# A change to a kernel

A Trainium2 kernel in raw Bass. Each change is traced through the code before it is run; then its result is given, and at the end why.

## The inputs

From the reference program:

~~~python
kernel_name = 'mk_flamingo_gated_d1_seqx_r4_3ae2ac'
~~~

The reference program's inputs, by name, type and shape:

~~~text
x: float32 [8, 512, 256]
ctx_1024: float32 [8, 512, 256]
g_xattn: float32 [1]
g_ffn: float32 [1]
L0_xattn_Wq: float32 [256, 256]
L0_xattn_bq: float32 [256]
L0_xattn_Wk: float32 [256, 256]
L0_xattn_bk: float32 [256]
L0_xattn_Wv: float32 [256, 256]
L0_xattn_bv: float32 [256]
L0_xattn_Wo: float32 [256, 256]
L0_xattn_bo: float32 [256]
L0_ffn_clip_x: float32 [1]
L0_ffn_clip_down: float32 [1]
L0_ffn_w_gate: float32 [704, 256]
L0_ffn_w_up: float32 [704, 256]
L0_ffn_w_down: float32 [256, 704]
~~~

## The kernel

This version passes the check below. Parts that the changes do not touch are left out, as marked.

~~~python
from contextlib import ExitStack
import concourse.bass as bass
from concourse import mybir
F32 = mybir.dt.float32
BF16 = mybir.dt.bfloat16
ALU = mybir.AluOpType
ACT = mybir.ActivationFunctionType
AX = mybir.AxisListType
RMAX = bass.bass_isa.ReduceOp.max
P = 128
B, S, D, H = 8, 512, 256, 16
DK = D // H
NC = S // P
DC = D // P
CT = B * P
BANK = 512
I = 704
IC = (I + P - 1) // P
IL = I - (IC - 1) * P
# ... lines 20 to 23 left out
K_PARTS = (0, 0, 1, 1, 2, 2, 0, 1)
Q_PARTS = (0, 1, 0, 1, 0, 1, 2, 2)
K_WRITTEN = (0, 1, 2, 3, 4)
Q_WRITTEN = (0, 1, 2, 3, 6)
WRITES = len(K_WRITTEN)
K_COPIED = ((5, 4, 1), (6, 0, 1), (7, 2, 1))
Q_COPIED = ((4, 0, 2), (7, 6, 1))
def bcast_rows(vec, n):
    return vec.rearrange("(a n) -> a n", a=1).to_broadcast([P, n])
def add_identity(pool, tile, value, done):
    pool.memset(tile, 0.0).then_inc(done, 1)
    pool.wait_ge(done, 1)
    pool.affine_select(out=tile, in_=tile, compare_op=ALU.not_equal, fill=value, base=0,
                       pattern=[[-1, P]], channel_multiplier=1).then_inc(done, 1)
class Chain:
    def __init__(self, eng, sem):
        self.eng, self.sem, self.n = eng, sem, 0
    def __call__(self, ins):
        self.n += 1
        ins.then_inc(self.sem, 1)
        self.eng.wait_ge(self.sem, self.n)
# ... lines 45 to 88 stand in the diff
        bk_s = sb("bk_s", [P, DC])
        stats = sb("stats", [P, B, 6])
# ... lines 91 to 111 stand in the diff
        UN = 8
        GROUPS = 2 * DC
        START = ((4,), (5,), (6,), (7, 8), (9, 10), (11, 12), (13, 14), (15,))
        def group(c, g):
            return (g // DC, g % DC) if c == 0 else (g % 2, g // 2)
        def turns(c, i):
            if c == 0:
# ... lines 119 to 125 stand in the diff
        with nc.Block() as block:
            @block.sync
            def _(sp):
                def load_ctx(c):
                    sp.dma_start(cb[:, c % 2], c_v[c]).then_inc(c_loaded[c % 2], 16)
# ... lines 131 to 143 stand in the diff
                    sp.dma_start(wrow[:, i * IC:i * IC + IC - 1, :],
# ... lines 145 to 152 stand in the diff
                        load_ctx(c + 2)
                        load_x(c + 2)
                    for g in range(GROUPS):
                        m, dc = group(c, g)
                        u = c * GROUPS + g
                        sp.wait_ge(s["part2_ready"], 2 * (u + 1))
                        sp.wait_ge(s["part3_ready"], 2 * (u + 1))
                        stack, plan, written = ((k_stack, K_PARTS, K_WRITTEN), (q_stack, Q_PARTS, Q_WRITTEN))[m]
                        h0 = dc * (H // DC)
# ... lines 162 to 187 stand in the diff
                    c, w = k // TR, k % TR
                    if w < TR // 2:
                        src = cb
# ... lines 191 to 202 left out
                    dc, bg = w % (TR // 2) // 2, w % 2
                    for j in range(4):
                        last = nc.tensor.transpose(psT[:, k % 2, j * P:(j + 1) * P],
                                                   src[:, c % 2, bg * 4 + j, dc * P:(dc + 1) * P], ident[:])
                    last.then_inc(s["transposed"], 1)
                def project(c, i):
# ... lines 209 to 215 stand in the diff
                        pe.wait_ge(s[copied], (c + 1) * TR // 2)
                    if u >= PSLOTS:
                        pe.wait_ge(s["rest_ready"], u - PSLOTS + 1)
                    for kc in range(DC):
                        last = nc.tensor.matmul(psP[:, u % PSLOTS, :], w_p[:, kc, dc * P:(dc + 1) * P],
# ... lines 221 to 226 stand in the diff
                        pe.wait_ge(s["id_b"], 2)
                    if t >= 2:
                        pe.wait_ge(s["w_stored"], t - 1)
                    else:
                        pe.wait_ge(s["x_copied"], NC * TR // 2)
                    rows = P if t % IC < IC - 1 else IL
# ... lines 233 to 240 left out
                    last.then_inc(s["w_turned"], 1)
                pe.wait_ge(s["id_f"], 2)
                for k in range(TR // 2):
                    turn(k)
                for c in range(NC):
                    for i in range(UN):
                        project(c, i)
                        for k in turns(c, i):
# ... lines 249 to 260 stand in the diff
                def root_of(c):
                    act.wait_ge(s["var_ready"], c + 1)
# ... lines 263 to 270 stand in the diff
                    rows = P if t % IC < IC - 1 else IL
                    if t < 2 * IC:
                        nc.scalar.activation(
                            wT[:, t // IC, :, (t % IC) * P:(t % IC) * P + rows],
                            psT[:, t % 2, :].bitcast(BF16)[:, 0:2 * P].rearrange("p (c n) -> p c n", n=P)[:, :, 0:rows],
                            ACT.Copy).then_inc(s["w_stored"], 1)
                    else:
                        nc.scalar.activation(wd_T[0:rows, t - 2 * IC, :], psT[0:rows, t % 2, :].bitcast(BF16)[:, 0:D],
                                             ACT.Copy).then_inc(s["w_stored"], 1)
                def second_part(u):
                    g, n = u // 2, u % 2
# ... lines 282 to 295 stand in the diff
                        (m, dc), n = group(c, i // 2), i % 2
                        u = c * UN + i
                        g = u // 2
                        bias = (bk_s, bq_s)[m]
                        act.wait_ge(s["projected"], u + 1)
                        if g >= GB and n == 0:
                            act.wait_ge(stacked[g % GB], 16 * WRITES * (g // GB))
                        nc.scalar.activation(parts[:, g % GB, 0, n * BANK:(n + 1) * BANK], psP[:, u % PSLOTS, :],
# ... lines 304 to 310 stand in the diff
                                copy_ctx(k)
# ... lines 312 to 321 stand in the diff
                def variance(c):
                    xc = xb[:, c % 2]
                    dve.wait_ge(x_loaded[c % 2], 16 * (c // 2 + 1))
                    for b in range(B):
                        last = nc.vector.bn_stats(stats[:, b, :], xc[:, b, :])
                    step(last)
                    for b in range(B):
                        last = nc.vector.bn_aggr(mv[:, b, :], stats[:, b, :])
                    step(last)
                    nc.vector.tensor_scalar(ve[:], mv[:, :, 1], EPS, None, ALU.add).then_inc(s["var_ready"], 1)
                def normalise(c):
# ... lines 333 to 343 left out
                def copy_x(k):
                    c, w = k // TR, k % TR - TR // 2
                    if c >= 2 and w == 0:
                        dve.wait_ge(s["projected"], (c - 1) * UN)
# ... lines 348 to 353 stand in the diff
                    regions = [(wrow[:, i * IC:i * IC + IC - 1, :], wrq[:, i * IC:i * IC + IC - 1, :],
                                i * IC, P, IC - 1) for i in range(2)]
                    regions += [(wrow[0:IL, i * IC + IC - 1:(i + 1) * IC, :], wrq[0:IL, i * IC + IC - 1:(i + 1) * IC, :],
# ... lines 357 to 384 left out
                dve.wait_ge(s["b_loaded"], 16 * 2 * DC)
                for c in range(NC):
                    for i in range(UN):
# ... lines 388 to 391 left out
                        if u >= UB:
                            dve.wait_ge(s["part3_ready"], u - UB + 1)
                        nc.vector.scalar_tensor_tensor(
# ... lines 395 to 434 stand in the diff
                def copy_rows(stack, dst, src, n):
                    sp.dma_start(stack[:, :, dst * DK:(dst + n) * DK, :].rearrange("c h d x -> (c h) (d x)"),
                                 stack[:, :, src * DK:(src + n) * DK, :].rearrange("c h d x -> (c h) (d x)")
                                 ).then_inc(rows_copied, 16)
# ... lines 439 to 538 stand in the diff
def attend(nc, sem, k_stack, q_stack, out_parts, ffn_small, x_first, keep):
    vpad, shift, ks, qs, out_s = keep["vpad"], keep["shift"], keep["ks"], keep["qs"], keep["out_s"]
    k_loaded, q_loaded, stored = keep["k_loaded"], keep["q_loaded"], keep["stored"]
    HB = B // 2
    STEPS = NC * H
    ALL = NC * STEPS
    LAG = 20
    SLAG = 17
    RING = 22
    PAIRS = H // 2
    QP = P // 2
# ... lines 550 to 557 stand in the diff
        e = sb("e", [P, RING // 2, QP, 2, B, 2])
        pair_sums = sb("pair_sums", [P, QP, PAIRS, 2])
        summed = sb("summed", [P, P])
        recip = sb("recip", [P, 2, P])
        minus, zero_w = keep["minus"], keep["zero_w"]
        ps = [es.enter_context(nc.psum_tensor(f"ps_att{i}", [P, BANK], F32)) for i in range(2)]
        recip_v = es.enter_context(nc.psum_tensor("recip_v", [P, BANK], F32))
        acc = es.enter_context(nc.psum_tensor("acc", [P, 4 * BANK], F32))
        (scored, exped, sum_done, recip_ready, recip_copied, pool_scaled, dve_scaled, multiplied,
         gathered) = (sem(n) for n in ("scored", "exped", "sum_done", "recip_ready",
# ... lines 568 to 571 left out
        def by_pairs(vec, n):
            return vec.rearrange("p (q a i) -> p q a i", a=1, i=2).to_broadcast([P, QP, n, 2])
        with nc.Block() as block:
            @block.sync
# ... lines 576 to 583 stand in the diff
                        nxt = (i + KRING) % STEPS
                        sp.dma_start(ks[:, nxt % KRING, :], k_stack[nxt // H, nxt % H]
                                     ).then_inc(k_loaded[nxt % KRING], 16)
                        if not last and i >= STEPS - H:
# ... lines 588 to 596 stand in the diff
                chunk(NC - 1, False, True)
                wo, bo, *scalars = ffn_small
                sp.dma_start(keep["wo_s"][:], wo.rearrange("(c p) n -> p c n", p=P)).then_inc(keep["small_loaded"], 16)
                sp.dma_start(keep["bo_s"][:], bcast_rows(bo, D)).then_inc(keep["small_loaded"], 16)
                for j, g in enumerate(scalars):
                    sp.dma_start(keep["gates"][:, j:j + 1], bcast_rows(g, 1)).then_inc(keep["small_loaded"], 16)
                sp.wait_ge(scored, 2 * ALL)
                sp.dma_start(keep["x_first"], x_first).then_inc(keep["x_loaded"][0], 16)
                for c in range(NC - 1):
                    sp.wait_ge(stored, 16 * B * (c + 1))
# ... lines 607 to 609 left out
            def _(pe):
                def scores(qc, i, half, waited):
                    kc, h = i // H, i % H
# ... lines 613 to 620 left out
                    for j in range(HB):
                        b = half * HB + j
                        last = nc.tensor.matmul(ps[half][:, j * P:(j + 1) * P], ks[:, i % KRING, b * P:(b + 1) * P],
                                                qs[:, h, b * P:(b + 1) * P], start=False, stop=j == HB - 1,
                                                skip_group_check=True)
# ... lines 626 to 665 left out
            def _(act):
                def gather(done):
                    act.wait_ge(multiplied, done)
                    nc.scalar.activation(out_s[:], acc[:], ACT.Copy).then_inc(gathered, 1)
                def chunk(qc, first):
                    for i in range(STEPS):
                        if not (first and i < RING):
                            act.wait_ge(multiplied, qc * STEPS + (i - RING + 1))
                        for half in range(2):
                            act.wait_ge(scored, qc * (2 * STEPS) + (2 * i + half + 1))
                            nc.scalar.activation(
                                e_at(qc * STEPS + i, half * HB, (half + 1) * HB).rearrange("p q b i -> p b q i"),
# ... lines 678 to 683 stand in the diff
                    chunk(qc, False)
                act.wait_ge(stored, (NC - 1) * 16 * B)
                gather(ALL)
            @block.gpsimd
            def _(pool):
                def chunk(qc, ending):
                    for i in range(STEPS):
                        kc = i // H
# ... lines 692 to 701 left out
            def _(dve):
                def scale(g, ending=False):
                    kc = g % STEPS // H
# ... lines 705 to 744 left out
def ffn(nc, sem, x, out_parts, out, keep):
    wT, wd_T, w_scale, wd_row = keep["wT"], keep["wd_T"], keep["w_scale"], keep["wd_row"]
# ... lines 747 to 750 left out
    PAIRS = B // 2
    with ExitStack() as es:
        def sb(name, shape, dt=F32):
            return es.enter_context(nc.sbuf_tensor(name, shape, dt))
# ... lines 755 to 774 left out
        with ExitStack() as e1:
            def sb1(name, shape, dt=F32):
                return e1.enter_context(nc.sbuf_tensor(name, shape, dt))
# ... lines 778 to 789 left out
                def _(sp):
                    for c in range(NC):
                        if c:
                            sp.dma_start(x2[:, c * B:(c + 1) * B, :], x_v[c]).then_inc(x_loaded[c], 16)
                        else:
                            store_sums(sp, out_parts[NC - 1:NC], keep["out_s"], keep["stored"])
                        if c == 1:
                            sp.wait_ge(keep["stored"], 16 * B * NC)
                            sp.dma_start(oT[:, NC - 1], out_parts[NC - 1].rearrange("(m p) b q -> p m (b q)", p=P)
                                         ).then_inc(keep["o_loaded"][NC - 1], 16)
# ... lines 800 to 834 left out
                    def root_of(c):
                        act.wait_ge(s["var_ready"], c + 1)
                        t = slice(c * B, (c + 1) * B)
                        nc.scalar.activation(root[:, t], ve[:, t], ACT.Sqrt).then_inc(s["root_ready"], 1)
# ... lines 839 to 867 left out
                    def variance(c):
                        for t in range(c * B, (c + 1) * B):
                            ins = nc.vector.bn_aggr(mv[:, t, :], stats[:, t, :])
                        step(ins)
                        t = slice(c * B, (c + 1) * B)
                        nc.vector.tensor_scalar(ve[:, t], mv[:, t, 1], EPS, None, ALU.add).then_inc(s["var_ready"], 1)
# ... lines 874 to 917 left out
        GB, UB, SB = 2, 4, 5
# ... lines 919 to 1062 left out
        with ExitStack() as e3:
# ... lines 1064 to 1066 left out
            with nc.Block() as block:
                @block.scalar
                def _(act):
                    def rounds(n):
                        nc.scalar.activation(hs[:, n], hs[:, n], ACT.Copy, scale=h_scale[:, 2:3], bias=MAGIC
                                             ).then_inc(s["h_rounded"], 1)
                    for n in range(NB):
                        rounds(n)
                        act.wait_ge(s["h_rounded"], n + 1)
                        if n >= 2:
                            act.wait_ge(s["down_ready"], n - 1)
                        nc.scalar.activation(hq[:, n % 2, DVE_H:IC], hs[:, n, DVE_H:IC], ACT.Copy, bias=-MAGIC
                                             ).then_inc(s["hq_act"], 1)
# ... lines 1080 to 1114 left out
                def _(pe):
                    for n in range(NB):
                        pe.wait_ge(s["hq_ready"], n + 1)
                        if n >= 4:
                            pe.wait_ge(s["down_used"], 2 * (n - 3))
                        for t in range(TB):
                            for j in range(IC):
                                rows = P if j < IC - 1 else IL
                                last = nc.tensor.matmul(psD[:, n % 4, t * D:(t + 1) * D], hq[0:rows, n % 2, j, t * P:(t + 1) * P],
                                                        wd_T[0:rows, j, :], start=j == 0, stop=j == IC - 1)
                        last.then_inc(s["down_ready"], 1)
                @block.sync
                def _(sp):
                    for n in range(NB):
                        for half in range(2):
                            sp.wait_ge(s["sum_ready"], 2 * n + half + 1)
                            c, b0 = n * TB // B, n * TB % B + 2 * half
                            t = n * TB + 2 * half
                            sp.dma_start(o_v[c, :, b0:b0 + 2, :], xn[:, t:t + 2, :]).then_inc(written, 16)
                    sp.wait_ge(written, 16 * 2 * NB)
def flamingo_block(nc, x, ctx_in, g_x, g_f, wq, bq, wk, bk, wv, bv, wo, bo, clip_x, clip_d, wg, wu, wd, out):
    k_stack = nc.dram_tensor("k_stack", [NC, H, P, CT], BF16, kind="Internal").ap()
    q_stack = nc.dram_tensor("q_stack", [NC, H, P, CT], BF16, kind="Internal").ap()
    out_parts = nc.dram_tensor("out_parts", [NC, D, B, P], F32, kind="Internal").ap()
    with ExitStack() as ctx:
        def sem(name):
# ... lines 1141 to 1146 stand in the diff
        for name, size in sizes:
            piece[name] = arena[:, at:at + size]
            at += size
        assert at <= NT // TB * IC * BANK
        tokens = piece["qs"].rearrange("p (m i b d) -> p m i b d", m=2, i=2, d=D)
        keep = {
# ... lines 1153 to 1155 left out
            "wd_row": sb("wd_row", [P, D], F32),
# ... lines 1157 to 1161 left out
            "qs": piece["qs"].bitcast(BF16).rearrange("p (h x) -> p h x", h=H),
            "out_s": piece["out_s"],
            "xb": tokens[:, 0], "cb": tokens[:, 1],
# ... lines 1165 to 1170 stand in the diff
            "o_loaded": [sem(f"o_loaded{c}") for c in range(NC)],
            "small_loaded": sem("small_loaded"),
            "x_first": piece["ks"].rearrange("p (b d) -> p b d", d=D),
            "x_loaded": [sem(f"x_again{c}") for c in range(NC)],
            "stored": sem("stored"),
        }
        with ExitStack() as att:
# ... lines 1178 to 1193 stand in the diff
_INS = ["x", "ctx_1024", "g_xattn", "g_ffn", "L0_xattn_Wq", "L0_xattn_bq", "L0_xattn_Wk", "L0_xattn_bk",
        "L0_xattn_Wv", "L0_xattn_bv", "L0_xattn_Wo", "L0_xattn_bo", "L0_ffn_clip_x", "L0_ffn_clip_down",
# ... lines 1196 to 1211 left out
~~~

## The check

Each version is built for the chip and then run in the instruction-level simulator with its race detector on. The run must end, and the outputs must be finite and agree with the reference within bounds. A version can fail by a data race, a semaphore race, a deadlock, NaN or inf, wrong values, a read of memory that it has not written, or a refusal by the build. The simulator fills memory that was never written with NaN and refuses most reads of bytes that still belong to an earlier tile.

## Change 1, to the kernel above

~~~diff
--- before.py
+++ after.py
@@ -45,44 +45,37 @@
 KRING = 4
 NT = NC * B
 TB = 4
-V_LEN = (H // 2) * 3 * DK
 GB = 3
-LANES = 2
-HALF = P // LANES
-def load_pair(sp, hp, k_stack, q_stack, k_head, q_head, loaded):
-    for j in range(LANES):
-        rows = slice(j * HALF, (j + 1) * HALF)
-        for head, stack in ((k_head, k_stack), (q_head, q_stack)):
-            sp.dma_start(head[rows, hp % 2], stack[:, hp * LANES + j, 0:HALF, :].rearrange("c p x -> p c x")
-                         ).then_inc(loaded[hp % 2], 16)
+HALF = P // 2
+HEAD_LOADED = 16 * 4
+def load_head(sp, h, k_stack, q_stack, k_dst, q_dst, loaded):
+    for j in range(2):
+        for dst, stack in ((k_dst, k_stack), (q_dst, q_stack)):
+            sp.dma_start(dst[j * HALF:(j + 1) * HALF], stack[:, h, 0:HALF, :].rearrange("c p x -> p c x")
+                         ).then_inc(loaded, 16)
 def prepare(nc, sem, x, ctx_in, wq, bq, wk, bk, wv, bv, wg, wu, wd, k_stack, q_stack, keep):
     wT, wd_T, w_scale, wd_row = keep["wT"], keep["wd_T"], keep["w_scale"], keep["wd_row"]
-    cT, ones, stacked, vpad = keep["cT"], keep["ones"], keep["stacked"], keep["vpad"]
+    stacked, vpad, xb, cb, drow, drq = (keep[n] for n in ("stacked", "vpad", "xb", "cb", "drow", "drq"))
     x_v = x.rearrange("b (c p) d -> c p b d", p=P)
     c_v = ctx_in.rearrange("b (c p) d -> c p b d", p=P)
-    UB = 3
-    spare = vpad.rearrange("p c b n -> p (c b n)")
-    at = [0]
-    def from_spare(n):
-        at[0] += n
-        return spare[:, at[0] - n:at[0]]
-    wrow = from_spare(2 * IC * D).rearrange("p (c n) -> p c n", n=D)
-    wrq = from_spare(IC * D).bitcast(BF16).rearrange("p (c n) -> p c n", n=D)
-    wk_s = from_spare(DC * D).rearrange("p (c n) -> p c n", n=D)
-    wq_s = from_spare(DC * D).rearrange("p (c n) -> p c n", n=D)
-    rest = from_spare(UB * BANK).rearrange("p (u n) -> p u n", n=BANK)
-    LATE = 20
-    assert at[0] <= LATE * V_LEN
-    at[0] = LATE * V_LEN
-    parts = from_spare(GB * 3 * CT // 2).bitcast(BF16).rearrange("p (g r n) -> p g r n", r=3, n=CT)
+    UB, PSLOTS = 3, 4
     with ExitStack() as es:
         def sb(name, shape, dt=F32):
             return es.enter_context(nc.sbuf_tensor(name, shape, dt))
         ident = sb("ident", [P, P])
         ident_b = sb("ident_b", [P, P], BF16)
         diag = sb("diag", [P, DC, P])
-        xb, cb = keep["xb"], keep["cb"]
+        ones = sb("ones", [P, P])
         xT = sb("xT", [P, 2, DC, CT])
+        cT = sb("cT", [P, 2, DC, CT])
+        wq_s = sb("wq_s", [P, DC, D])
+        wk_s = sb("wk_s", [P, DC, D])
+        wv_s = sb("wv_s", [P, DC, D])
+        bv_s = sb("bv_s", [P, D])
+        rest = sb("rest", [P, UB, BANK])
+        parts = sb("parts", [P, GB, 3, CT], BF16)
+        wrow = sb("wrow", [P, 2 * IC, D])
+        wrq = sb("wrq", [P, 2 * IC, D], BF16)
         wq_p = sb("wq_p", [P, DC, D])
         wk_p = sb("wk_p", [P, DC, D])
         bq_s = sb("bq_s", [P, DC])
@@ -91,21 +84,19 @@
         mv = sb("mv", [P, B, 2])
         ve = sb("ve", [P, B])
         root = sb("root", [P, B])
+        warm = sb("warm", [P, B])
         rstd = sb("rstd", [P, B])
         tmp = sb("tmp", [P, B])
-        drow = keep["drow"]
-        drq = keep["drq"]
         w_max = sb("w_max", [P, 2 * IC + DC])
         w_inv = sb("w_inv", [P, 2 * IC + DC])
         psT = es.enter_context(nc.psum_tensor("psT", [P, 2, BANK], F32))
-        psP = es.enter_context(nc.psum_tensor("psP", [P, 5, BANK], F32))
-        psW = es.enter_context(nc.psum_tensor("psW", [P, BANK], F32))
-        PSLOTS = 5
+        psP = es.enter_context(nc.psum_tensor("psP", [P, PSLOTS, BANK], F32))
+        psV = es.enter_context(nc.psum_tensor("psV", [P, 2, BANK], F32))
         s = {n: sem(n) for n in (
-            "wk_loaded", "wq_loaded", "b_loaded", "ffn_w_loaded", "id_f", "id_b", "ones_set", "var_ready", "root_ready",
+            "wk_loaded", "wq_loaded", "b_loaded", "v_w_loaded", "ffn_w_loaded", "v_projected", "v_stored", "id_f", "id_b", "ones_set", "var_ready", "root_ready",
             "xn_ready", "transposed", "c_copied", "x_copied", "projected", "part1_ready", "rest_ready",
             "part2_ready", "part3_ready", "chain", "w_quantised", "w_turned",
-            "w_stored", "diag_set", "wd_row_ready", "w_chain", "w_permuted")}
+            "w_stored", "diag_set", "wd_row_ready", "w_chain", "w_permuted", "minus_set", "zeros_set", "v_zeroed", "warmed")}
         x_loaded = [sem(f"x_loaded{i}") for i in range(2)]
         c_loaded = [sem(f"c_loaded{i}") for i in range(2)]
         TR = 2 * DC * 2
@@ -119,7 +110,13 @@
                 return START[i]
             return ((c + 1) * TR + i,) if c + 1 < NC else ()
         def weight_turns(c, i):
-            return range(2 * i, 2 * i + 2) if c + 1 == NC else ()
+            if c + 1 < NC:
+                return ()
+            return range(2 * i, 2 * i + 2) if i + 1 < UN else range(2 * i, 3 * IC)
+        def v_turn(c, i):
+            if c == 0 and i < B // 2:
+                return i
+            return B // 2 + i // 2 if c == 1 and i % 2 else None
         def written_before(u):
             for i in range(GB):
                 yield i, 16 * WRITES * len(range(i, u, GB))
@@ -131,13 +128,15 @@
                 def load_x(c):
                     sp.dma_start(xb[:, c % 2], x_v[c]).then_inc(x_loaded[c % 2], 16)
                 load_ctx(0)
-                sp.dma_start(wk_s, wk.rearrange("(c p) n -> p c n", p=P)).then_inc(s["wk_loaded"], 16)
+                sp.dma_start(wk_s[:], wk.rearrange("(c p) n -> p c n", p=P)).then_inc(s["wk_loaded"], 16)
                 load_x(0)
-                sp.dma_start(wq_s, wq.rearrange("(c p) n -> p c n", p=P)).then_inc(s["wq_loaded"], 16)
+                sp.dma_start(wq_s[:], wq.rearrange("(c p) n -> p c n", p=P)).then_inc(s["wq_loaded"], 16)
                 for dst, src in ((bk_s, bk), (bq_s, bq)):
                     for dc in range(DC):
                         sp.dma_start(dst[:, dc:dc + 1], src[dc * P:(dc + 1) * P].rearrange("(h d o) -> d h o", d=DK, o=1),
                                      allow_slow_non_contiguous=True).then_inc(s["b_loaded"], 16)
+                sp.dma_start(wv_s[:], wv.rearrange("(c p) n -> p c n", p=P)).then_inc(s["v_w_loaded"], 16)
+                sp.dma_start(bv_s[:], bcast_rows(bv, D)).then_inc(s["v_w_loaded"], 16)
                 load_ctx(1)
                 load_x(1)
                 for i, w in enumerate((wg, wu)):
@@ -145,8 +144,6 @@
                                  w[0:(IC - 1) * P, :].rearrange("(c p) n -> p c n", p=P)).then_inc(s["ffn_w_loaded"], 16)
                     sp.dma_start(wrow[0:IL, i * IC + IC - 1, :], w[(IC - 1) * P:I, :]).then_inc(s["ffn_w_loaded"], 16)
                 sp.dma_start(drow, wd.rearrange("(c p) n -> p c n", p=P)).then_inc(s["ffn_w_loaded"], 16)
-                sp.dma_start(keep["wv_s"][:], wv.rearrange("(c p) n -> p c n", p=P)).then_inc(keep["v_weights_loaded"], 16)
-                sp.dma_start(keep["bv_s"][:], bcast_rows(bv, D)).then_inc(keep["v_weights_loaded"], 16)
                 for c in range(NC):
                     if c + 2 < NC:
                         sp.wait_ge(s["transposed"], TR * (c + 1))
@@ -162,26 +159,25 @@
                         for r in written:
                             sp.dma_start(stack[c, h0:h0 + H // DC, r * DK:(r + 1) * DK, :].rearrange("h d x -> d h x"),
                                          parts[:, u % GB, plan[r], :]).then_inc(stacked[u % GB], 16)
-                        if u == NC * GROUPS - 2:
-                            for i, count in written_before(u):
-                                sp.wait_ge(stacked[i], count)
-                            load_pair(sp, 0, k_stack, q_stack, keep["k_head"], keep["q_head"], keep["head_loaded"])
-                load_pair(sp, 1, k_stack, q_stack, keep["k_head"], keep["q_head"], keep["head_loaded"])
+                for i, count in written_before(NC * GROUPS - 2):
+                    sp.wait_ge(stacked[i], count)
+                sp.wait_ge(s["w_turned"], 3 * IC)
+                load_head(sp, 0, k_stack, q_stack, keep["k_first"], keep["q_first"], keep["first_loaded"])
             @block.gpsimd
             def _(pool):
+                pool.memset(ones[:], 1.0).then_inc(s["ones_set"], 1)
                 add_identity(pool, ident[:], 1.0, s["id_f"])
                 add_identity(pool, ident_b[:], 1.0, s["id_b"])
-                pool.memset(ones[:], 1.0).then_inc(s["ones_set"], 1)
+                add_identity(pool, keep["minus"][:], -0.5, s["minus_set"])
+                pool.memset(keep["zero_w"][:], 0.0).then_inc(s["zeros_set"], 1)
                 for u in range(NC * UN):
                     g, n = u // 2, u % 2
                     col = slice(n * BANK, (n + 1) * BANK)
                     pool.wait_ge(s["part2_ready"], u + 1)
                     nc.gpsimd.tensor_tensor(parts[:, g % GB, 2, col], rest[:, u % UB, :], parts[:, g % GB, 1, col],
                                             ALU.subtract).then_inc(s["part3_ready"], 1)
-                pool.wait_ge(s["part3_ready"], NC * UN)
-                pool.wait_ge(s["w_turned"], 3 * IC)
-                pool.memset(spare[:, 0:LATE * V_LEN].rearrange("p (r e d) -> p r e d", e=3, d=DK)[:, :, 1, :], 0.0
-                            ).then_inc(keep["v_zeroed"], 1)
+                pool.memset(vpad.rearrange("p c b (r e d) -> p (c b r) e d", e=3, d=DK)[:, :, 1, :], 0.0
+                            ).then_inc(s["v_zeroed"], 1)
             @block.tensor
             def _(pe):
                 def turn(k):
@@ -209,7 +205,7 @@
                     (m, dc), n = group(c, i // 2), i % 2
                     u = c * UN + i
                     w_p, copied = ((wk_p, "c_copied"), (wq_p, "x_copied"))[m]
-                    aT = cT[:, c] if m == 0 else xT[:, c % 2]
+                    aT = (cT, xT)[m][:, c % 2]
                     if n == 0:
                         if c == 0:
                             pe.wait_ge(s["w_permuted"], m + 1)
@@ -221,6 +217,19 @@
                                                 aT[:, kc, n * BANK:(n + 1) * BANK],
                                                 start=kc == 0, stop=kc == DC - 1)
                     last.then_inc(s["projected"], 1)
+                def project_v(v):
+                    c, b2 = v // (B // 2), v % (B // 2)
+                    if v == 0:
+                        pe.wait_ge(s["v_w_loaded"], 32)
+                    if v >= 2:
+                        pe.wait_ge(s["v_stored"], v - 1)
+                    for j in range(2):
+                        b = 2 * b2 + j
+                        for kc in range(DC):
+                            last = nc.tensor.matmul(psV[:, v % 2, j * D:(j + 1) * D],
+                                                    cT[:, c % 2, kc, b * P:(b + 1) * P], wv_s[:, kc, :],
+                                                    start=kc == 0, stop=kc == DC - 1)
+                    last.then_inc(s["v_projected"], 1)
                 def turn_weights(t):
                     if t == 0:
                         pe.wait_ge(s["w_quantised"], 1)
@@ -249,12 +258,15 @@
                             turn(k)
                         for t in weight_turns(c, i):
                             turn_weights(t)
-                for t in range(2 * UN, 3 * IC):
-                    turn_weights(t)
+                        if v_turn(c, i) is not None:
+                            project_v(v_turn(c, i))
+                for v in range(B, NC * B // 2):
+                    project_v(v)
                 pe.wait_ge(s["diag_set"], 1)
                 pe.wait_ge(s["ones_set"], 1)
+                pe.wait_ge(s["w_stored"], 3 * IC)
                 for dc in range(DC):
-                    last = nc.tensor.matmul(psW[:, dc * P:(dc + 1) * P], ones[:], diag[:, dc, :], start=True, stop=True)
+                    last = nc.tensor.matmul(psT[:, 0, dc * P:(dc + 1) * P], ones[:], diag[:, dc, :], start=True, stop=True)
                 last.then_inc(s["wd_row_ready"], 1)
             @block.scalar
             def _(act):
@@ -263,8 +275,11 @@
                     nc.scalar.activation(root[:], ve[:], ACT.Sqrt).then_inc(s["root_ready"], 1)
                 def copy_ctx(k):
                     c, w = k // TR, k % TR
+                    if c >= 2 and w == 0:
+                        act.wait_ge(s["projected"], (c - 1) * UN)
+                        act.wait_ge(s["v_projected"], (c - 1) * B // 2)
                     act.wait_ge(s["transposed"], k + 1)
-                    nc.scalar.activation(cT[:, c, w // 2, (w % 2) * BANK:(w % 2 + 1) * BANK],
+                    nc.scalar.activation(cT[:, c % 2, w // 2, (w % 2) * BANK:(w % 2 + 1) * BANK],
                                          psT[:, k % 2, :], ACT.Copy).then_inc(s["c_copied"], 1)
                 def store_weights(t):
                     act.wait_ge(s["w_turned"], t + 1)
@@ -282,14 +297,17 @@
                     act.wait_ge(s["rest_ready"], u + 1)
                     nc.scalar.activation(parts[:, g % GB, 1, n * BANK:(n + 1) * BANK], rest[:, u % UB, :],
                                          ACT.Copy).then_inc(s["part2_ready"], 1)
+                act.wait_ge(s["ones_set"], 1)
+                nc.scalar.activation(warm[:], ones[:, 0:B], ACT.Sqrt).then_inc(s["warmed"], 1)
                 for w_p, w_s, loaded in ((wk_p, wk_s, "wk_loaded"), (wq_p, wq_s, "wq_loaded")):
                     act.wait_ge(s[loaded], 16)
                     nc.scalar.activation(w_p[:].rearrange("p c (e d h) -> p (c e) d h", e=DC, d=DK),
-                                         w_s.rearrange("p c (e h d) -> p (c e) d h", e=DC, d=DK),
+                                         w_s[:].rearrange("p c (e h d) -> p (c e) d h", e=DC, d=DK),
                                          ACT.Copy).then_inc(s["w_permuted"], 1)
                 for k in range(TR // 2):
                     copy_ctx(k)
-                root_of(0)
+                    if k == 0:
+                        root_of(0)
                 act.wait_ge(s["b_loaded"], 16 * 2 * DC)
                 for c in range(NC):
                     for i in range(UN):
@@ -304,7 +322,7 @@
                                              ACT.Identity, bias=bias[:, dc:dc + 1]).then_inc(s["part1_ready"], 1)
                         if u:
                             second_part(u - 1)
-                        if i == 1 and c + 1 < NC:
+                        if i == (1 if c else 4) and c + 1 < NC:
                             root_of(c + 1)
                         for k in turns(c, i):
                             if k % TR < TR // 2:
@@ -312,10 +330,8 @@
                         for t in weight_turns(c, i):
                             store_weights(t)
                 second_part(NC * UN - 1)
-                for t in range(2 * UN, 3 * IC):
-                    store_weights(t)
                 act.wait_ge(s["wd_row_ready"], 1)
-                nc.scalar.activation(wd_row[:], psW[:, 0:D], ACT.Copy).then_inc(s["w_stored"], 1)
+                nc.scalar.activation(wd_row[:], psT[:, 0, 0:D], ACT.Copy).then_inc(s["w_stored"], 1)
             @block.vector
             def _(dve):
                 step = Chain(dve, s["chain"])
@@ -348,6 +364,17 @@
                     dve.wait_ge(s["transposed"], k + 1)
                     nc.vector.tensor_copy(xT[:, c % 2, w // 2, (w % 2) * BANK:(w % 2 + 1) * BANK],
                                           psT[:, k % 2, :]).then_inc(s["x_copied"], 1)
+                def store_v(v):
+                    c, b2 = v // (B // 2), v % (B // 2)
+                    dve.wait_ge(s["v_projected"], v + 1)
+                    if v == 0:
+                        dve.wait_ge(s["v_w_loaded"], 32)
+                    for j in range(2):
+                        last = nc.vector.tensor_tensor(
+                            vpad[:, c, 2 * b2 + j, :].rearrange("p (r e d) -> p r e d", e=3, d=DK)[:, :, 0:3:2, :],
+                            psV[:, v % 2, j * D:(j + 1) * D].rearrange("p (r e d) -> p r e d", e=2, d=DK),
+                            bv_s[:].rearrange("p (r e d) -> p r e d", e=2, d=DK), ALU.add)
+                    last.then_inc(s["v_stored"], 1)
                 def weight_steps():
                     wstep = Chain(dve, s["w_chain"])
                     dve.wait_ge(s["ffn_w_loaded"], 16 * 5)
@@ -395,40 +422,41 @@
                             out=rest[:, u % UB, :], in0=psP[:, u % PSLOTS, :], scalar=(bk_s, bq_s)[m][:, dc:dc + 1],
                             in1=parts[:, g % GB, 0, n * BANK:(n + 1) * BANK], op0=ALU.add, op1=ALU.subtract
                         ).then_inc(s["rest_ready"], 1)
-                        if i == 0 and c + 1 < NC:
-                            variance(c + 1)
-                        if i == 2 and c + 1 < NC:
-                            normalise(c + 1)
                         for k in turns(c, i):
                             if k % TR >= TR // 2:
                                 copy_x(k)
+                        if v_turn(c, i) is not None:
+                            store_v(v_turn(c, i))
+                        if i == (0 if c else 3) and c + 1 < NC:
+                            variance(c + 1)
+                        if i == (2 if c else 4) and c + 1 < NC:
+                            normalise(c + 1)
                         if c >= 1:
                             next(pieces, None)
                 for _ in pieces:
                     pass
+                for v in range(B, NC * B // 2):
+                    store_v(v)
 def maxima(nc, sem, k_stack, q_stack, keep):
-    shift, stacked, loaded = keep["shift"], keep["stacked"], keep["head_loaded"]
-    k_head, q_head, cT, vpad = keep["k_head"], keep["q_head"], keep["cT"], keep["vpad"]
-    wv_s, bv_s, ones = keep["wv_s"], keep["bv_s"], keep["ones"]
-    PAIRS = H // LANES
-    GROUPS = PAIRS * B
+    shift, stacked = keep["shift"], keep["stacked"]
+    LANES = 2
+    GROUPS = B // LANES
+    UNITS = GROUPS * NC
     RING = 2
     COPIED = NC - 1
-    V_UNITS = NC * B // 2
-    V_EVERY = GROUPS // V_UNITS
-    LATE = 20
-    def v_unit(g):
-        return g // V_EVERY if g % V_EVERY == 1 else None
     with ExitStack() as es:
+        k_head = es.enter_context(nc.sbuf_tensor("k_head", [P, 2, NC, CT], BF16))
+        q_head = es.enter_context(nc.sbuf_tensor("q_head", [P, 2, NC, CT], BF16))
         copies = es.enter_context(nc.sbuf_tensor("copies", [P, RING, COPIED, LANES * S], BF16))
         high = es.enter_context(nc.sbuf_tensor("high", [P, NC, LANES * S], BF16))
-        ps_copy = es.enter_context(nc.psum_tensor("ps_copy", [P, 2, LANES * S], F32))
-        ps_direct = es.enter_context(nc.psum_tensor("ps_direct", [P, LANES * S], F32))
-        psV = es.enter_context(nc.psum_tensor("psV", [P, 2, BANK], F32))
-        (to_copy, to_max, copied, updated, high_set, folded, v_projected, v_stored, rows_copied, minus_set,
-         zeros_set) = (sem(n) for n in (
-             "max_to_copy", "max_to_max", "max_copied", "max_updated", "high_set", "max_folded", "v_projected",
-             "v_stored", "rows_copied", "minus_set", "zeros_set"))
+        ps = es.enter_context(nc.psum_tensor("ps_max", [P, NC, LANES * S], F32))
+        loaded = [sem(f"head_loaded{i}") for i in range(2)]
+        scored, copied, updated, high_set, folded, rows_copied = (
+            sem(n) for n in ("max_scored", "max_copied", "max_updated", "high_set", "max_folded", "rows_copied"))
+        def k_of(h):
+            return k_head[:, h % 2] if h else keep["k_first"]
+        def q_of(h):
+            return q_head[:, h % 2] if h else keep["q_first"]
         with nc.Block() as block:
             @block.sync
             def _(sp):
@@ -439,100 +467,64 @@
                 for i in range(GB):
                     sp.wait_ge(stacked[i], 16 * WRITES * len(range(i, NC * 2 * DC, GB)))
                 later = [(k_stack, *rows) for rows in K_COPIED] + [(q_stack, *rows) for rows in Q_COPIED]
-                copy_rows(*later[0])
-                for hp in range(2, PAIRS):
-                    sp.wait_ge(to_max, (hp - 1) * B)
-                    load_pair(sp, hp, k_stack, q_stack, k_head, q_head, loaded)
-                    if hp - 1 < len(later):
-                        copy_rows(*later[hp - 1])
+                for h in range(1, H):
+                    if h >= 3:
+                        sp.wait_ge(scored, (h - 1) * UNITS)
+                    load_head(sp, h, k_stack, q_stack, k_of(h), q_of(h), loaded[h % 2])
+                    if 2 <= h < 2 + len(later):
+                        copy_rows(*later[h - 2])
                 sp.wait_ge(rows_copied, 16 * len(later))
                 for h in range(H):
                     if h < KRING:
                         sp.dma_start(keep["ks"][:, h, :], k_stack[0, h]).then_inc(keep["k_loaded"][h], 16)
                     sp.dma_start(keep["qs"][:, h, :], q_stack[0, h]).then_inc(keep["q_loaded"][h], 16)
-            @block.gpsimd
-            def _(pool):
-                for i in range(GB):
-                    pool.wait_ge(stacked[i], 16 * WRITES * len(range(i, NC * 2 * DC, GB)))
-                pool.memset(vpad.rearrange("p c b n -> p (c b n)")[:, LATE * V_LEN:].rearrange(
-                    "p (r e d) -> p r e d", e=3, d=DK)[:, :, 1, :], 0.0).then_inc(keep["v_zeroed"], 1)
-                add_identity(pool, keep["minus"][:], -1.0, minus_set)
-                pool.memset(keep["zero_w"][:], 0.0).then_inc(zeros_set, 1)
             @block.tensor
             def _(pe):
-                def tile(dst, hp, b, kc):
-                    for j in range(LANES):
-                        rows = slice(j * HALF, (j + 1) * HALF)
-                        last = nc.tensor.matmul(
-                            dst[:, j * S:(j + 1) * S], k_head[rows, hp % 2, kc, b * P:(b + 1) * P],
-                            q_head[rows, hp % 2].rearrange("p c (b q) -> p c b q", q=P)[:, :, b, :], start=True, stop=True)
-                    return last
-                def project_v(v):
-                    c, b2 = v // (B // 2), v % (B // 2)
-                    if v == 0:
-                        pe.wait_ge(keep["v_weights_loaded"], 32)
-                    if v >= 2:
-                        pe.wait_ge(v_stored, v - 1)
-                    nc.tensor.matmul(psV[:, v % 2, :], ones[0:1, :], bv_s[0:1, :].rearrange("p (a n) -> p a n", a=1)
-                                     .to_broadcast([1, 2, D]), start=True, stop=False, skip_group_check=True)
-                    for j in range(2):
-                        b = 2 * b2 + j
-                        for kc in range(DC):
-                            last = nc.tensor.matmul(psV[:, v % 2, j * D:(j + 1) * D], cT[:, c, kc, b * P:(b + 1) * P],
-                                                    wv_s[:, kc, :], start=False, stop=kc == DC - 1, skip_group_check=True)
-                    last.then_inc(v_projected, 1)
-                for g in range(GROUPS):
-                    hp, b = g // B, g % B
-                    if b == 0:
-                        pe.wait_ge(loaded[hp % 2], (hp // 2 + 1) * 16 * 2 * LANES)
-                    for kc in range(COPIED):
-                        a = g * COPIED + kc
-                        if a >= 2:
-                            pe.wait_ge(copied, a - 1)
-                        tile(ps_copy[:, a % 2, :], hp, b, kc).then_inc(to_copy, 1)
-                    if g:
-                        pe.wait_ge(updated, 2 * g - 1)
-                    tile(ps_direct, hp, b, COPIED).then_inc(to_max, 1)
-                    if v_unit(g) is not None:
-                        project_v(v_unit(g))
+                for g in range(H * GROUPS):
+                    h, bp = g // GROUPS, g % GROUPS
+                    if h == 0:
+                        if bp == 0:
+                            pe.wait_ge(keep["first_loaded"], HEAD_LOADED)
+                    elif bp == 0:
+                        pe.wait_ge(loaded[h % 2], (h + 1) // 2 * HEAD_LOADED if h % 2 else h // 2 * HEAD_LOADED)
+                    for kc in range(NC):
+                        if g and kc == COPIED:
+                            pe.wait_ge(updated, g * 2 - 1)
+                        elif g:
+                            pe.wait_ge(copied, g * COPIED + (kc + 1 - COPIED))
+                        for j in range(LANES):
+                            b = bp * LANES + j
+                            last = nc.tensor.matmul(
+                                ps[:, kc, j * S:(j + 1) * S], k_of(h)[:, kc, b * P:(b + 1) * P],
+                                q_of(h).rearrange("p c (b q) -> p c b q", q=P)[:, :, b, :], start=True, stop=True)
+                        last.then_inc(scored, 1)
             @block.scalar
             def _(act):
-                def store_v(v):
-                    c, b2 = v // (B // 2), v % (B // 2)
-                    if v == 0:
-                        act.wait_ge(keep["v_zeroed"], 2)
-                    act.wait_ge(v_projected, v + 1)
-                    nc.scalar.activation(
-                        vpad[:, c, 2 * b2:2 * b2 + 2, :].rearrange("p b (r e d) -> p (b r) e d", e=3, d=DK)[:, :, 0:3:2, :],
-                        psV[:, v % 2, :].rearrange("p (r e d) -> p r e d", e=2, d=DK), ACT.Copy).then_inc(v_stored, 1)
-                for g in range(GROUPS):
+                for g in range(H * GROUPS):
                     if g >= RING:
                         act.wait_ge(updated, 2 * (g - RING) + 2)
                     for kc in range(COPIED):
-                        a = g * COPIED + kc
-                        act.wait_ge(to_copy, a + 1)
-                        nc.scalar.activation(copies[:, g % RING, kc, :], ps_copy[:, a % 2, :], ACT.Copy).then_inc(copied, 1)
-                    if g >= 1 and v_unit(g - 1) is not None:
-                        store_v(v_unit(g - 1))
+                        act.wait_ge(scored, g * NC + (kc + 1))
+                        nc.scalar.activation(copies[:, g % RING, kc, :], ps[:, kc, :], ACT.Copy).then_inc(copied, 1)
             @block.vector
             def _(dve):
                 nc.vector.memset(high[:], LOWEST).then_inc(high_set, 1)
                 dve.wait_ge(high_set, 1)
-                for g in range(GROUPS):
+                for g in range(H * GROUPS):
                     if g:
                         dve.wait_ge(updated, 2 * g - 1)
-                    dve.wait_ge(to_max, g + 1)
-                    nc.vector.tensor_tensor(high[:, COPIED, :], ps_direct[:], high[:, COPIED, :], ALU.max
+                    dve.wait_ge(scored, g * NC + NC)
+                    nc.vector.tensor_tensor(high[:, COPIED, :], ps[:, COPIED, :], high[:, COPIED, :], ALU.max
                                             ).then_inc(updated, 1)
                     if g:
                         dve.wait_ge(updated, 2 * g)
                     dve.wait_ge(copied, (g + 1) * COPIED)
                     nc.vector.tensor_tensor(high[:, 0:COPIED, :], copies[:, g % RING], high[:, 0:COPIED, :], ALU.max
                                             ).then_inc(updated, 1)
-                dve.wait_ge(updated, 2 * GROUPS)
+                dve.wait_ge(updated, 2 * GROUPS * H)
                 nc.vector.tensor_tensor(shift[:], high[:, :, 0:S], high[:, :, S:2 * S], ALU.max).then_inc(folded, 1)
-def store_sums(sp, rows_out, out_s, stored):
-    for b in range(B):
+def store_sums(sp, rows_out, out_s, stored, some=range(B)):
+    for b in some:
         rows = slice(32 * (b % (B // 2)), 32 * (b % (B // 2) + 1))
         sp.dma_start(rows_out[:, :, b, :].rearrange("a (r p) q -> p (a r) q", p=32),
                      out_s[rows, :].rearrange("p (r b q) -> p r b q", b=2, q=P)[:, :, b // (B // 2), :]).then_inc(stored, 16)
@@ -550,8 +542,8 @@
     def pool_share(i, ending):
         i %= STEPS
         if ending and i >= STEPS - H:
-            return 3 if i < STEPS - H // 2 else 2
-        return 6 if i % 2 else 5
+            return 2 if i % 4 == 3 else 3
+        return 7 if i % 2 else 6
     with ExitStack() as es:
         def sb(name, shape, dt=F32):
             return es.enter_context(nc.sbuf_tensor(name, shape, dt))
@@ -576,8 +568,8 @@
             def _(sp):
                 def chunk(qc, first, last):
                     for i in range(STEPS):
-                        if i == LAG + 2 and not first:
-                            store(qc - 1)
+                        if LAG + 2 <= i < LAG + 2 + B and not first:
+                            store(qc - 1, i - LAG - 2)
                         if last and i + KRING >= STEPS:
                             continue
                         sp.wait_ge(scored, qc * (2 * STEPS) + (2 * i + 2))
@@ -588,9 +580,10 @@
                             h = i % H
                             sp.dma_start(qs[:, h, :], q_stack[bass.ds(qc + 1, 1), h].rearrange("a p x -> (a p) x")
                                          ).then_inc(q_loaded[h], 16)
-                def store(qc):
-                    sp.wait_ge(gathered, qc + 1)
-                    store_sums(sp, out_parts[bass.ds(qc, 1)], out_s, stored)
+                def store(qc, b):
+                    if b == 0:
+                        sp.wait_ge(gathered, qc + 1)
+                    store_sums(sp, out_parts[bass.ds(qc, 1)], out_s, stored, (b,))
                 chunk(0, True, False)
                 for qc in range(1, NC - 1):
                     chunk(qc, False, False)
@@ -678,6 +671,8 @@
                                 ps[half][:].rearrange("p (b q i) -> p b q i", b=HB, i=2), ACT.Exp,
                                 scale=DK ** -0.5).then_inc(exped, 1)
                         if i == LAG - 1 and not first:
+                            if qc >= 2:
+                                act.wait_ge(stored, 16 * B * (qc - 1))
                             gather(qc * STEPS)
                 chunk(0, True)
                 for qc in range(1, NC):
@@ -1141,6 +1136,7 @@
             return ctx.enter_context(nc.semaphore(name))
         def sb(name, shape, dt):
             return ctx.enter_context(nc.sbuf_tensor(name, shape, dt))
+        V_LEN = (H // 2) * 3 * DK
         sizes = (("qs", H * CT // 2), ("vpad", NC * B * V_LEN), ("ks", KRING * CT // 2), ("out_s", 4 * BANK))
         arena = sb("arena", [P, NT // TB * IC * BANK], F32)
         at, piece = 0, {}
@@ -1165,6 +1161,8 @@
             "drow": piece["out_s"][:, 0:DC * I].rearrange("p (c n) -> p c n", n=I),
             "drq": piece["ks"].bitcast(BF16)[:, 0:DC * I].rearrange("p (c n) -> p c n", n=I),
             "oT": piece["qs"].rearrange("p (c m x) -> p c m x", c=NC, m=DC),
+            "k_first": piece["ks"].bitcast(BF16).rearrange("p (c x) -> p c x", c=NC),
+            "q_first": piece["out_s"].bitcast(BF16).rearrange("p (c x) -> p c x", c=NC),
             "hs": arena[:].rearrange("p (n j x) -> p n j x", j=IC, x=BANK),
             "k_loaded": [sem(f"k_loaded{i}") for i in range(KRING)],
             "q_loaded": [sem(f"q_loaded{h}") for h in range(H)],
@@ -1178,16 +1176,10 @@
             keep["shift"] = att.enter_context(nc.sbuf_tensor("shift", [P, NC, S], BF16))
             keep["minus"] = att.enter_context(nc.sbuf_tensor("minus", [P, P], BF16))
             keep["zero_w"] = att.enter_context(nc.sbuf_tensor("zero_w", [P, P], BF16))
-            with ExitStack() as first:
-                for name, shape, dt in (("cT", [P, NC, DC, CT], F32), ("wv_s", [P, DC, D], F32), ("bv_s", [P, D], F32),
-                                        ("ones", [P, P], F32), ("k_head", [P, 2, NC, CT], BF16),
-                                        ("q_head", [P, 2, NC, CT], BF16)):
-                    keep[name] = first.enter_context(nc.sbuf_tensor(name, shape, dt))
-                keep["stacked"] = [sem(f"stacked{i}") for i in range(GB)]
-                keep["head_loaded"] = [sem(f"head_loaded{i}") for i in range(2)]
-                keep["v_weights_loaded"], keep["v_zeroed"] = sem("v_weights_loaded"), sem("v_zeroed")
-                prepare(nc, sem, x, ctx_in, wq, bq, wk, bk, wv, bv, wg, wu, wd, k_stack, q_stack, keep)
-                maxima(nc, sem, k_stack, q_stack, keep)
+            keep["stacked"] = [sem(f"stacked{i}") for i in range(GB)]
+            keep["first_loaded"] = sem("first_loaded")
+            prepare(nc, sem, x, ctx_in, wq, bq, wk, bk, wv, bv, wg, wu, wd, k_stack, q_stack, keep)
+            maxima(nc, sem, k_stack, q_stack, keep)
             attend(nc, sem, k_stack, q_stack, out_parts, (wo, bo, g_x, g_f, clip_x, clip_d),
                    x[:, 0:P, :].rearrange("b p d -> p b d"), keep)
         ffn(nc, sem, x, out_parts, out, keep)
~~~

### Trace

1. The hunks, in order.
 - Top: `load_pair` becomes `load_head` (same 64 rows in both partition halves). In `prepare`, `cT` becomes [P,2,DC,CT]; `parts`, `rest`, `wrow`, `wrq`, `wq_s`, `wk_s`, `wv_s`, `bv_s`, `ones` become local SBUF tensors. PSUM is psT 2, psP 4, psV 2 banks.
 - Schedules: `weight_turns` absorbs t = 16, 17; `v_turn` is new.
 - Sync: V weights load early; `load_head(0)` goes into `k_first`/`q_first` after waits.
 - Pool: `minus` gets -0.5 on its diagonal, and the rest of the `vpad` zeros move here. PE/DVE: `project_v`/`store_v` move here. ACT: warm-up, reuse waits on `cT`, `psT` instead of psW.
 - `maxima`: one head at a time; `k_head`, `q_head`, `copies`, `high` are local; `ps` is [P,4,1024].
 - `attend`: stores are spread over steps, ACT waits on `stored`. Block function: `k_first` in `ks`, `q_first` in `out_s`; the `first` stack goes.

2. Does the doubled contraction spoil the shift? Rows 0 to 63 sit in both halves, so each score is twice the 64-row sum. The max is doubled exactly, and `add_identity(pool, keep["minus"][:], -0.5, ...)` halves it. The old code contracted 64 rows per lane with -1.0. The values agree.

3. PSUM in `maxima`: 4 * 1024 * 4 = 16384 bytes, all 8 banks; each matmul writes 512 fp32, one bank. PE at g=1, kc=0 waits `copied` 3 + (1 - 3) = 1; kc=2 waits 3; kc=3 waits `updated` 1. Each unit has its two banks freed before it is rewritten. At g=63 the values are 187, 188 and 189 copies and 125 updates, all reachable.

4. Head loads: h=1 waits 64 on loaded[1], h=2 64 on loaded[0], h=3 128 on loaded[1]. Sync waits `scored` (h-1)*16 before h >= 3, so head h-2 has been read. Heads 1 and 2 use slots not yet loaded. These counts close.

5. `cT` reuse: c=2 copies begin in c=1, i=0, and wait `projected` 8 and `v_projected` 4. V units 0 to 3 run at c=0, i=0..3. For c=3 the waits are 16 and 8; units 4 to 7 run at c=1, i=1,3,5,7. Units 8 to 15 use chunks 2 and 3, which nothing overwrites. psV alternates with `v_stored` v-1. No cycle appears.

6. `psT` for the down row: PE waits `w_stored` 18, so ACT has read both slots; x copies finished by c=3 (`turn_weights` t=0 waits `x_copied`). The normalise order for chunk 1 (variance i=3, root and normalise i=4) precedes the first x turn k=12 at i=5. Both close.

7. `k_first` lies over `drq` and `q_first` over `drow`. Sync waits `w_turned` 18, after all quantised weights have been turned, so both are finished with.

8. Space: old locals under `first` were 69120 bytes, with about 22.8 KB in `prepare`. The new `prepare` locals sum to about 89.9 KB, below that 91.9 KB. `maxima` needs 53248, which is less. The arena is 24576 words as before.

9. `attend`: gather for qc=2 waits `stored` 16*8*1, which is store(0) complete; the later count for qc=3 is 256. `sp` issues all eight parts at i = 22 to 29. These close.

10. Now the lifetime of `parts`, which was in `vpad` and is now freed at the end of `prepare`. Who still reads it then? Sync issues for unit u five DMAs `parts[:, u % GB, plan[r], :]` with `.then_inc(stacked[u % GB], 16)`. The closing waits are `written_before(NC * GROUPS - 2)`, i.e. u < 14: slots 0, 1, 2 have 5, 5, 4 units. Units 14 (slot 2) and 15 (slot 0) are not waited for. ACT's wait for g=15 covers only `stacked[0]` 5*80, through u=12. The other engines wait on no `stacked` semaphore in `prepare`. A block end orders the engines, but the DMA page of the Trainium skill makes the completion semaphore the ordering a kernel has for a DMA; issuing it proves nothing.

11. Which tensors take that memory next? Offsets from the common base in `prepare`: ident 0, ident_b 512, diag 768, ones 1792, xT 2304, cT 18688, wq_s 35072, wk_s 37120, wv_s 39168, bv_s 41216, rest 42240, parts 48384. Slot 0 of `parts` is 48384 to 54528. In `maxima`: k_head 0, q_head 16384, copies 32768, high 45056 to 53248. So `high` covers parts 0 and 1 and some of part 2 of slot 0, the source of unit 15.

12. Is the write of `high` ordered after unit 15? DVE's first line in the block is `nc.vector.memset(high[:], LOWEST)`, with only `high_set` after it. The `stacked` waits in `maxima` are on sync alone, and no DVE wait precedes the memset. The removed Pool loop `pool.wait_ge(stacked[i], ...)` in `maxima` had guarded just this reuse, when `parts` lay in `vpad`. So the DMAs of unit 15 read bytes that the memset may overwrite, with nothing ordering them. Later updates of `high` are no earlier.

13. Could time hide it? Pool's zeroing of `vpad` and the V tail after unit 15 may let the DMAs finish first, but that is no ordering. Damaged bytes would be LOWEST in a stack row, so wrong values could follow, yet the detector meets the unordered access first.

14. Forecast: other places close; the memset of `high` against unit 15's reads of `parts` is unordered on every schedule, assuming plain stack reuse of freed SBUF. A data race is expected.

Verdict before the run: it fails with a data race (chance of passing: 12 in 100).

### Result

The version failed with a data race.

~~~text
RaceCondition: Single-core race (core 0)
WRITE(high) without proper synchronization with prior op READ(parts) that updates stacked0 to 448, but this WRITE only waited on stacked0 >= 400. The prior op is SDMA packets on HWDGE queue of SP (qSPDynamicHW) engines 0,1,2,3,4,5,6,7,8,9,10,11,12,13,14,15 (#98 on engine 0).
Prior Instruction I-184 :  SP DMACopy out=[dt.bfloat16@q_stack_set+7372800:[[1024, 16], [131072, 8], [1, 1024]]] in=[dt.bfloat16@parts_set:[[9216, 128], [1, 1], [1, 1024]]] queue=qSPDynamicHW mode=Copy oob_is_err=True cce_op=AluOpType.bypass single_packet=False ant_dge_precooked=False  update:S[stacked0]+=16
Current Instruction I-2656 : DVE Memset out=[dt.bfloat16@high_set:[[4096, 128], [1, 4096]]] mode=Const constant=65378  update:S[high_set]++1
~~~

## Trying a fix

Step 12 found this race. The message's WRITE(high) is the memset; its READ(parts) is unit 15's third DMA, taking `stacked0` from 432 to 448. The inherited wait reaches only 400, through unit 12. DVE must wait for all of slot 0's 480 before writing.

~~~diff
--- before.py
+++ after.py
@@ -509,4 +509,6 @@
             @block.vector
             def _(dve):
+                for i in range(GB):
+                    dve.wait_ge(stacked[i], 16 * WRITES * len(range(i, NC * 2 * DC, GB)))
                 nc.vector.memset(high[:], LOWEST).then_inc(high_set, 1)
                 dve.wait_ge(high_set, 1)
~~~

DVE now waits for 480, 400 and 400, the totals of six, five and five units, all issued before `maxima`, so the waits can be met. Sync holds the same waits before its loads into `k_head` and `q_head`, and `copies` ends at 45056, below `parts`. No memory or semaphore is added. The remaining risk is a second fault behind the first, in the left-out lines, in `attend` or in the values. Chance of passing: 85 in 100.

The patched version passed the check.

The run confirms that the race is gone and that no second one shows; the patched version was not run on a chip. The patch cures the fault. It gives up the overlap of the memset with the last stack writes, and its wait for slot 2 is more than `high` needs. "DVE must wait" is too strong: full waits on sync before the end of `prepare` would order every engine.

## Why change 1 failed

The deciding rule, from the DMA page of the Trainium skill, is that only the full completion semaphore shows that a DMA is done; for these DMAs, issued by sync, the block end passes on only the waits already made. Before the change `parts` lay in `vpad`, outside the memory of `high`, and Pool's `stacked` waits guarded its late zeroing. A chip has the same unordered overlap, so a late read would store LOWEST into a stack row; not run.

The trace in hindsight. Steps 10 to 12 decided it.

The message shows that `high` takes bytes of `parts`, as step 14's condition of stack reuse has it, and the pass bears out its forecast that the other places close, as far as the check sees. They leave unsettled whether timing hides the overlap on a chip (step 13, not run). Step 7's claim that `drow` is finished with rests partly on left-out lines; the patched version passed with it unchanged.

To carry over. When a DMA source moves from a long-lived buffer into a scope that is freed, check that the completion of its last DMAs is awaited before the scope's block ends, or that each write of the reused bytes is ordered after it, by a wait on the writing engine or by a signal from an engine that has waited; a wait on one engine in the next block does not by itself cover another.
